# A change to a kernel

A Trainium2 kernel in raw Bass. Each change is traced through the code before it is run; then its result is given, and at the end why.

## The inputs

From the reference program:

~~~python
kernel_name = 'mk_xattn_ffn_d4_seqx_r8_bd74b4'
~~~

The reference program's inputs, by name, type and shape:

~~~text
x: float32 [16, 128, 128]
ctx_1024: float32 [16, 77, 128]
mask_BxSxS2_ik0: int32 [16, 128, 77]
mask_BxS2_bk0: bool [16, 77]
L0_xattn_W: float32 [128, 128]
L0_xattn_b: float32 [128]
L0_ffn_Wg: float32 [128, 8]
L0_ffn_bg: float32 [8]
L0_ffn_W1: float32 [8, 128, 128]
L0_ffn_b1: float32 [8, 128]
L0_ffn_W2: float32 [8, 128, 128]
L0_ffn_b2: float32 [8, 128]
L1_xattn_Wq: float32 [1024, 128]
L1_xattn_bq: float32 [1024]
L1_xattn_Wk: float32 [1024, 128]
L1_xattn_bk: float32 [1024]
L1_xattn_Wv: float32 [1024, 128]
L1_xattn_bv: float32 [1024]
L1_xattn_Wo: float32 [128, 1024]
L1_ffn_Wr: float32 [8, 128]
L1_ffn_br: float32 [8]
L1_ffn_W1: float32 [8, 512, 128]
L1_ffn_b1: float32 [8, 512]
L1_ffn_W2: float32 [8, 128, 512]
L1_ffn_b2: float32 [8, 128]
L1_ffn_ln_w: float32 [128]
L1_ffn_ln_b: float32 [128]
L2_xattn_Wq: float32 [128, 128]
L2_xattn_bq: float32 [128]
L2_xattn_Wk: float32 [128, 128]
L2_xattn_bk: float32 [128]
L2_xattn_Wv: float32 [128, 128]
L2_xattn_bv: float32 [128]
L2_ffn_U1: float32 [128, 32]
L2_ffn_V1: float32 [32, 512]
L2_ffn_b1: float32 [512]
L2_ffn_U2: float32 [512, 32]
L2_ffn_V2: float32 [32, 128]
L2_ffn_b2: float32 [128]
L3_xattn_kv_gate: float32 []
L3_xattn_gamma_media: float32 [128]
L3_xattn_beta_media: float32 [128]
L3_xattn_gamma_lat: float32 [128]
L3_xattn_beta_lat: float32 [128]
L3_xattn_Wq: float32 [128, 512]
L3_xattn_Wk: float32 [128, 512]
L3_xattn_Wv: float32 [128, 512]
L3_xattn_Wout: float32 [512, 128]
L3_ffn_ln1_g: float32 [128]
L3_ffn_ln1_b: float32 [128]
L3_ffn_ln2_g: float32 [128]
L3_ffn_ln2_b: float32 [128]
L3_ffn_wq: float32 [128, 128]
L3_ffn_bq: float32 [128]
L3_ffn_wk: float32 [128, 128]
L3_ffn_bk: float32 [128]
L3_ffn_wv: float32 [128, 128]
L3_ffn_bv: float32 [128]
L3_ffn_wo: float32 [128, 128]
L3_ffn_bo: float32 [128]
L3_ffn_gate_w: float32 [128, 8]
L3_ffn_gate_b: float32 [8]
L3_ffn_w1: float32 [8, 128, 512]
L3_ffn_b1: float32 [8, 512]
L3_ffn_w2: float32 [8, 512, 128]
L3_ffn_b2: float32 [8, 128]
~~~

## The kernel

This version passes the check below. Parts that the changes do not touch are left out, as marked.

~~~python
from contextlib import ExitStack
import numpy as np
import concourse.bass as bass
from concourse import mybir
F32 = mybir.dt.float32
I32 = mybir.dt.int32
U8 = mybir.dt.uint8
ALU = mybir.AluOpType
ACT = mybir.ActivationFunctionType
AX = mybir.AxisListType
P = 128
T = 16
J = 4
G = T // J
GT = J * P
KC = 77
E = 8
F = 512
FC = F // P
H1, D1 = 16, 64
C1 = H1 * D1 // P
H3, D3 = 8, 64
C3 = H3 * D3 // P
K3 = KC + P
HS, DS = 16, 8
RANK = 32
EPS = 1e-5
EPS_POST = 1e-12
NEG0 = -1000000.0
NEG3 = -1e30
LSW = P + HS
W_SMALL = [("ident", P), ("headmask", HS), ("l0_w", P), ("l0_b", 1), ("f0_wg", E), ("f0_bg", 1), ("f0_b1", E),
# ... lines 33 to 38 left out
W_ROWS = [("f1_lnw", P), ("f1_lnb", P), ("l2_bv", P), ("f2_b2", P), ("s_bv", P), ("s_bo", P)]
def columns(table):
    at, out = 0, {}
    for name, width in table:
        out[name] = (at, at + width)
        at += width
    return out, at
SMALL, N_SMALL = columns(W_SMALL)
ROWS, N_ROWS = columns(W_ROWS)
class Chain:
    def __init__(self, eng, sem):
        self.eng, self.sem, self.n = eng, sem, 0
    def link(self, ins):
        ins.then_inc(self.sem, 1)
        self.n += 1
    def after(self):
        self.eng.wait_ge(self.sem, self.n)
    def restart(self):
        self.after()
        self.eng.sem_clear(self.sem)
        self.n = 0
def build(nc, x_d, ctx_d, ctxT_d, mask0_d, mask3_d, small_d, rows_d, f0_d, l1_d, f1_d, l3_d, f3_d, out_d):
    with ExitStack() as ctx:
        def sb(name, shape, dt=F32):
            return ctx.enter_context(nc.sbuf_tensor(name, shape, dt))
        def sem(name):
            return ctx.enter_context(nc.semaphore(name))
        x_res = sb("x_res", [P, T * P])
        xl_res = sb("xl_res", [P, T * P])
        xnT = sb("xnT", [P, T * P])
        ctx_sb = sb("ctx_sb", [KC, T * (P + 1)])
        ctxT_sb = sb("ctxT_sb", [P, T * KC])
        mask0_sb = sb("mask0_sb", [P, T * KC], I32)
        mask3_sb = sb("mask3_sb", [P, T * KC], U8)
        small = sb("small", [P, N_SMALL])
        rows = sb("rows", [P, N_ROWS])
        f0_sb = sb("f0_sb", [P, 2 * E * P])
        w16_sb = sb("w16_sb", [P, 4 * 1024])
        w32_sb = sb("w32_sb", [P, 2 * E * F])
        cw = sb("cw", [P, J * E])
        big = sb("big", [P, 2 * FC * GT])
# ... lines 80 to 105 left out
        psum = ctx.enter_context(nc.psum_tensor("psum", [P, 8 * 512], F32))
        bank = [psum[:, i * 512:(i + 1) * 512] for i in range(8)]
        def W(name, rows_=P):
            a, b = SMALL[name]
            return small[0:rows_, a:b]
        def R(name):
            a, b = ROWS[name]
            return rows[:, a:b]
        ident = W("ident")
        unmask_f = mask0_sb[:, :].bitcast(F32)
        in_small, in_ctx, in_rows, in_masks = sem("in_small"), sem("in_ctx"), sem("in_rows"), sem("in_masks")
        in_x = [sem(f"in_x{q}") for q in range(G)]
        in_mask3 = sem("in_mask3")
        in_f0, in_w16, in_w32 = sem("in_f0"), sem("in_w16"), sem("in_w32")
        out_done = sem("out_done")
        consts_ready = sem("consts_ready")
        dve_order = sem("dve_order")
        pool_order = sem("pool_order")
        var_ready, rstd_ready = sem("var_ready"), sem("rstd_ready")
        xn_ready, xnt_psum, xnT_ready = sem("xn_ready"), sem("xnt_psum"), sem("xnT_ready")
        x_final = sem("x_final")
        madd_ready = sem("madd_ready")
        LN_PER = [1, 1, 1, 1, 2, 1, 2, 2, 1]
        LN_BASE = [G * sum(LN_PER[:i]) for i in range(len(LN_PER) + 1)]
        def toks(t, n=P):
            return bass.ds(t * n, n)
        def grp(t):
            return t.rearrange("p (j d) -> p j d", j=J)
# ... lines 134 to 150 left out
        def ln_pool(pool, n):
            pool.wait_ge(var_ready, n + 1)
            pool.tensor_tensor(rstd[:, :], ve[:, :], mhalf[:, :], ALU.pow).then_inc(rstd_ready, 1)
# ... lines 154 to 159 left out
            def x_stats():
                ln_stats_dve(dve, ch, x_g, EPS)
# ... lines 162 to 177 left out
        def tail_dve(dve, ch, p, g):
            for part in tail_parts_dve(dve, ch, p, g):
                part()
        def tail_pool(pool, p, g):
            for i in range(LN_PER[p]):
                ln_pool(pool, LN_BASE[p] + g * LN_PER[p] + i)
        def tail_pe(pe, p, g):
            pe.wait_ge(xn_ready, G * p + g + 1)
            pe.wait_ge(xnT_ready, G * p + g + 1)
            for j in range(J):
                ins = pe.transpose(bank[7][:, j * P:(j + 1) * P], xnG[:, j * P:(j + 1) * P], ident)
            ins.then_inc(xnt_psum, 1)
        def tail_act(act, p, g):
            act.wait_ge(xnt_psum, G * p + g + 2)
            gain = {6: "l3_gl", 7: "s_g1", 8: "s_g2"}.get(p)
            if gain:
                shift = {6: "l3_bl", 7: "s_b1", 8: "s_b2"}[p]
                ins = act.activation(xnT[:, toks(g, GT)], bank[7][:, :], ACT.Identity, bias=W(shift), scale=W(gain))
            else:
                ins = act.copy(xnT[:, toks(g, GT)], bank[7][:, :])
            ins.then_inc(xnT_ready, 1)
        def input_ready(eng, p, g):
            eng.wait_ge(xnT_ready, G * p + g + 2)
        def after(eng, semaphore, value):
            if not (isinstance(value, int) and value <= 0):
                eng.wait_ge(semaphore, value)
        class OneHead:
            def __init__(s, tag, p):
                s.tag, s.p = tag, p
                s.q_psum, s.q_ready = sem(f"{tag}_q_psum"), sem(f"{tag}_q_ready")
                s.k_psum, s.k_ready = sem(f"{tag}_k_psum"), sem(f"{tag}_k_ready")
                s.v_psum, s.v_ready = sem(f"{tag}_v_psum"), sem(f"{tag}_v_ready")
                s.s_psum, s.shift_ready, s.exp_ready = sem(f"{tag}_s_psum"), sem(f"{tag}_shift_ready"), sem(f"{tag}_exp_ready")
                s.pt_psum, s.pt_ready, s.o_psum = sem(f"{tag}_pt_psum"), sem(f"{tag}_pt_ready"), sem(f"{tag}_o_psum")
                s.ct_ready, s.o_used = sem(f"{tag}_ct_ready"), sem(f"{tag}_o_used")
# ... lines 213 to 215 left out
        def vrow(t, n):
            return ctx_sb[:, bass.ds(t * (P + 1), n)]
        def onehead_pe(pe, A, g, tail):
            first = A is A0
            if g is not G:
                input_ready(pe, A.p, g)
                after(pe, A.q_ready, g)
                pe.matmul(bank[0][:, :], W("l0_w") if first else W("l2_wq"), xnT[:, toks(g, GT)],
                          start=True, stop=True).then_inc(A.q_psum, 1)
                if not first:
                    pe.wait_ge(A.ct_ready, g + 1)
                    pe.matmul(bank[2][:, 0:J * KC], W("l2_wk"), ctxTg[:, :], start=True, stop=True).then_inc(A.k_psum, 1)
            if not (isinstance(g, int) and g == 0):
                pe.wait_ge(A.exp_ready, g)
                for j in range(J):
                    ins = pe.transpose(bank[4][0:KC, j * P:(j + 1) * P], ebuf[:, j * KC:(j + 1) * KC], ident)
                ins.then_inc(A.pt_psum, 1)
            if g is not G:
                pe.wait_ge(A.q_ready, g + 1)
                if not first:
                    pe.wait_ge(A.k_ready, g + 1)
                for j in range(J):
                    keys = ctxT_sb[:, bass.ds((g * J + j) * KC, KC)] if first else kT[:, j * KC:(j + 1) * KC]
                    ins = pe.matmul(bank[1][:, j * KC:(j + 1) * KC], qT1[:, j * P:(j + 1) * P], keys, start=True, stop=True)
                ins.then_inc(A.s_psum, 1)
            if not (isinstance(g, int) and g == 0):
                pe.wait_ge(A.pt_ready, g)
                if not first:
                    pe.wait_ge(A.v_ready, g)
                after(pe, A.o_used, g - 1)
                for j in range(J):
                    t = (g - 1) * J + j
                    vals = ctx_sb[0:KC, bass.ds(t * (P + 1), P + 1)] if first else kv[0:KC, j * (P + 1):(j + 1) * (P + 1)]
                    ins = pe.matmul(bank[5 + j // 2][:, (j % 2) * 256:(j % 2) * 256 + P + 1], pT[0:KC, j * P:(j + 1) * P],
                                    vals, start=True, stop=True)
                ins.then_inc(A.o_psum, 1)
            if g is not G and not first:
                after(pe, A.v_ready, g)
                for j in range(J):
                    ins = pe.matmul(bank[3][0:KC, j * P:(j + 1) * P], ctxTg[:, j * KC:(j + 1) * KC], W("l2_wv"),
                                    start=True, stop=True)
                ins.then_inc(A.v_psum, 1)
            tail()
        def onehead_act(act, A, g, tail):
            first = A is A0
            if g is not G:
                act.wait_ge(A.q_psum, g + 1)
                act.activation(qT1, bank[0][:, :], ACT.Identity, bias=W("l0_b") if first else W("l2_bq")).then_inc(A.q_ready, 1)
                if not first:
                    act.wait_ge(A.k_psum, g + 1)
                    act.activation(kT[:, 0:J * KC], bank[2][:, 0:J * KC], ACT.Identity, bias=W("l2_bk")).then_inc(A.k_ready, 1)
            if not (isinstance(g, int) and g == 0):
                act.wait_ge(A.pt_psum, g)
                act.copy(pT[0:KC, 0:GT], bank[4][0:KC, :]).then_inc(A.pt_ready, 1)
            if g is not G:
                act.wait_ge(A.shift_ready, g + 1)
                act.activation(ebuf[:, 0:J * KC], madd[:, :] if first else tmp[:, 0:J * KC], ACT.Exp,
                               scale=1.0 if first else float(P) ** -0.5).then_inc(A.exp_ready, 1)
            tail()
        def onehead_dve(dve, ch, A, g):
            first = A is A0
            if g is not G:
                dve.wait_ge(A.s_psum, g + 1)
                src = bank[1][:, 0:J * KC]
                if first:
                    ch.link(dve.scalar_tensor_tensor(out=tmp[:, 0:J * KC], in0=unmask_f[:, bass.ds(g * J * KC, J * KC)],
                                                     scalar=NEG0, in1=src, op0=ALU.mult, op1=ALU.add))
                    ch.after()
                    src = tmp[:, 0:J * KC]
                src = src.rearrange("p (j k) -> p j k", j=J)
                ch.link(dve.tensor_reduce(mx[:, 0:J], src, AX.X, ALU.max))
                ch.after()
                dst = (madd[:, :] if first else tmp[:, 0:J * KC]).rearrange("p (j k) -> p j k", j=J)
                dve.tensor_tensor(dst, src, mx[:, 0:J, None].to_broadcast((P, J, KC)), ALU.subtract).then_inc(A.shift_ready, 1)
            if not (isinstance(g, int) and g == 0):
                dve.wait_ge(A.o_psum, g)
                for i in range(2):
                    o = bank[5 + i][:, :].rearrange("p (j d) -> p j d", j=2)
                    ch.link(dve.reciprocal(rs[:, 2 * i:2 * i + 2, None], o[:, :, P:P + 1]))
                ch.after()
                for j in range(J):
                    xt = x_res[:, toks((g - 1) * J + j)]
                    ch.link(dve.scalar_tensor_tensor(out=xt, in0=bank[5 + j // 2][:, (j % 2) * 256:(j % 2) * 256 + P],
                                                     scalar=rs[:, j:j + 1], in1=xt, op0=ALU.mult, op1=ALU.add))
                ch.after()
                dve.sem_inc(A.o_used, 1)
            if g is not G and not first:
                dve.wait_ge(A.v_psum, g + 1)
                vals = kv[0:KC, 0:J * (P + 1)].rearrange("p (j d) -> p j d", j=J)
                ch.link(dve.memset(vals[:, :, P:P + 1], 1.0))
                dve.tensor_tensor(vals[:, :, 0:P], grp(bank[3][0:KC, :]),
                                  R("l2_bv")[0:KC, None, :].to_broadcast((KC, J, P)), ALU.add).then_inc(A.v_ready, 1)
                ch.after()
        def onehead_pool(pool, g):
            after(pool, A2.v_psum, g)
            pool.tensor_copy(ctxTg[:, :], ctxT_sb[:, bass.ds(g * J * KC, J * KC)]).then_inc(A2.ct_ready, 1)
        gl_psum, gl_ready, g_psum, cw_ready = sem("gl_psum"), sem("gl_ready"), sem("g_psum"), sem("cw_ready")
        gap_ready, gexp_ready = sem("gap_ready"), sem("gexp_ready")
        h_psum, hT_ready, y_psum, y_used = sem("h_psum"), sem("hT_ready"), sem("y_psum"), sem("y_used")
        cwg_ready, cwt_psum, cwT_ready = sem("cwg_ready"), sem("cwt_psum"), sem("cwT_ready")
        H_BANKS = 4
        class Experts:
            def __init__(s, k, p, fc, func, w, wg, bg, b1, b2, top):
                s.k, s.p, s.fc, s.func, s.w, s.wg, s.bg, s.b1, s.b2, s.top = k, p, fc, func, w, wg, bg, b1, b2, top
            def w1(s, e, c):
                return s.w[:, (e * s.fc + c) * P:(e * s.fc + c + 1) * P]
# ... lines 322 to 324 left out
        M0 = Experts(0, 1, 1, ACT.Gelu, f0_sb, "f0_wg", "f0_bg", "f0_b1", "f0_b2", 1)
        M1 = Experts(1, 3, FC, ACT.Gelu, w32_sb, "f1_wr", "f1_br", "f1_b1", "f1_b2", 2)
        M3 = Experts(2, 8, FC, ACT.Relu, w32_sb, "f3_wg", "f3_bg", "f3_b1", "f3_b2", 1)
        HT_BASE = {0: H_BANKS, 1: H_BANKS + G * E, 2: H_BANKS + G * E + G * E * FC}
        YJ = E + 1
# ... lines 330 to 342 left out
            def te(t):
                return t[:, :].rearrange("p (j e) -> p j e", j=J)
            def wide(v):
                return v[:, :, None].to_broadcast((P, J, E))
# ... lines 347 to 383 left out
        def route_pool(pool, g):
            pool.wait_ge(gap_ready, g + 1)
            pool.tensor_tensor(rv[3][:, :], euler[:, :], rv[2][:, :], ALU.pow).then_inc(gexp_ready, 1)
        def experts_pe(pe, M, g, tail):
            rhs = xnT[:, toks(g, GT)]
            n = E * M.fc
            def hidden(e, some=None):
                for c in some or range(M.fc):
                    k = e * M.fc + c
                    pe.wait_ge(hT_ready, HT_BASE[M.k] + g * n + k - H_BANKS + 1)
                    pe.matmul(bank[k % H_BANKS][:, :], M.w1(e, c), rhs, start=True, stop=True).then_inc(h_psum, 1)
            def y_job(i):
                after(pe, y_used, G * YJ * M.k + g * YJ + (i - 1 if i else 0))
                return bank[5 + i % 2]
            def biases():
                y = y_job(E)
                pe.wait_ge(cwT_ready, G * M.k + g + 1)
                for j in range(J):
                    ins = pe.matmul(y[:, j * P:(j + 1) * P], cwT[:, j * P:(j + 1) * P], W(M.b2, E), start=True, stop=True)
                ins.then_inc(y_psum, 1)
            def out(e):
                if M is M0 and e == 0 and isinstance(g, int):
                    pe.wait_ge(A0.o_used, G)
                y = y_job(e)
                pe.wait_ge(hT_ready, HT_BASE[M.k] + g * n + (e + 1) * M.fc)
                for j in range(J):
                    for c in range(M.fc):
                        at = ((e % 2) * M.fc + c) * GT + j * P
                        ins = pe.matmul(y[:, j * P:(j + 1) * P], big[:, at:at + P], M.w2(e, c),
                                        start=(c == 0), stop=(c == M.fc - 1))
                ins.then_inc(y_psum, 1)
            route_pe(pe, M, g)
            hidden(0)
            pe.wait_ge(gl_ready, G * M.k + g + 1)
            hidden(1, [0])
            route_back_pe(pe, M, g)
            if M.fc > 1:
                hidden(1, range(1, M.fc))
            for e in range(E):
                out(e)
                if e + 2 < E:
                    hidden(e + 2)
                if e == 2:
                    tail()
                if e == 3:
                    pe.wait_ge(cwg_ready, G * M.k + g + 1)
                    pe.wait_ge(xnT_ready, G * M.p + G + 1 + (0 if M is M3 else g))
                    for j in range(J):
                        ins = pe.transpose(bank[7][0:E, j * P:(j + 1) * P], cw[:, j * E:(j + 1) * E], ident)
                    ins.then_inc(cwt_psum, 1)
            biases()
        def experts_act(act, M, g, tail):
            n = E * M.fc
            def hidden(e):
                for c in range(M.fc):
                    k = e * M.fc + c
                    act.wait_ge(h_psum, HT_BASE[M.k] - H_BANKS + g * n + k + 1)
                    if c == 0:
                        after(act, y_psum, G * YJ * M.k + g * YJ + (e - 1 if e >= 2 else 0))
                    at = ((e % 2) * M.fc + c) * GT
                    act.activation(big[:, at:at + GT], bank[k % H_BANKS][:, :], M.func,
                                   bias=W(M.b1)[:, k:k + 1]).then_inc(hT_ready, 1)
            route_act(act, M, g)
            hidden(0)
            hidden(1)
            for e in range(2, E):
                hidden(e)
                if e == 4:
                    tail()
                if e == 5:
                    act.wait_ge(cwt_psum, G * M.k + g + 1)
                    act.copy(cwT[:, :], bank[7][0:E, :]).then_inc(cwT_ready, 1)
        def experts_dve(dve, ch, M, g):
            route_dve(dve, ch, M, g)
            w = cw[:, :].rearrange("p (j e) -> p j e", j=J)
            for i in range(YJ):
                n = G * YJ * M.k + g * YJ + i + 1
                dve.wait_ge(y_psum, n)
                y = bank[5 + i % 2]
                if i == 0:
                    dve.tensor_tensor(grp(acc[:, :]), grp(y[:, :]), w[:, :, 0:1].to_broadcast((P, J, P)),
                                      ALU.mult).then_inc(y_used, 1)
                    dve.wait_ge(y_used, n)
                elif i == E:
                    dve.tensor_tensor(acc[:, :], y[:, :], acc[:, :], ALU.add).then_inc(y_used, 1)
                    dve.wait_ge(y_used, n)
                else:
                    dve.tensor_tensor(grp(tmp[:, :]), grp(y[:, :]), w[:, :, i:i + 1].to_broadcast((P, J, P)),
                                      ALU.mult).then_inc(y_used, 1)
                    dve.wait_ge(y_used, n)
                    ch.link(dve.tensor_tensor(acc[:, :], acc[:, :], tmp[:, :], ALU.add))
                    ch.after()
            x_g = x_res[:, toks(g, GT)]
            xl_g = xl_res[:, toks(g, GT)]
            if M is M1:
                ch.link(dve.tensor_tensor(acc[:, :], acc[:, :], xl_g, ALU.add))
                ch.after()
                ln_stats_dve(dve, ch, grp(acc[:, :]), EPS_POST)
                ln_apply_dve(dve, ch, grp(acc[:, :]), grp(tmp[:, :]), LN_BASE[4] + g * LN_PER[4])
                for name, op in (("f1_lnw", ALU.mult), ("f1_lnb", ALU.add)):
                    ch.link(dve.tensor_tensor(grp(tmp[:, :]), grp(tmp[:, :]), R(name)[:, None, :].to_broadcast((P, J, P)), op))
                    ch.after()
                ch.link(dve.tensor_tensor(x_g, x_g, tmp[:, :], ALU.add))
                ch.after()
            else:
                ch.link(dve.tensor_tensor(x_g, x_g, acc[:, :], ALU.add))
                ch.after()
                if M is M3:
                    ch.link(dve.tensor_tensor(x_g, x_g, xl_g, ALU.add))
                    ch.after()
# ... lines 494 to 498 left out
        NJ = 2 * J
        LAST = NJ - 1
        class Heads:
            def __init__(s, k, p, nh, d, nk, scale, wo):
                s.k, s.p, s.nh, s.d, s.nk, s.scale, s.wo = k, p, nh, d, nk, scale, wo
                s.jh = nh // 2
                s.sl = s.jh // 2
                s.oc = nh * d // P
                s.slot = 1 if nk == P else 2
        HL1 = Heads(0, 2, H1, D1, KC, D1 ** -0.5, lambda c: w16_sb[:, 3072 + c * P:3072 + (c + 1) * P])
        HL3 = Heads(1, 6, H3, D3, K3, D3 ** -0.5, lambda c: w16_sb[:, 1536 + c * P:1536 + (c + 1) * P])
        HLS = Heads(2, 7, HS, DS, P, DS ** -0.5, lambda c: W("s_wo"))
        def e_slot(A, i):
            return ebuf[:, (i % 2) * 1024:(i % 2) * 1024 + A.jh * A.nk]
        def u_of(A, u):
            return (u % 2) * A.sl + u // 2 if A is HL3 else u
# ... lines 515 to 518 left out
            def __init__(s, pe, A, g):
                s.pe, s.A, s.g = pe, A, g
                s.nb = NJ * (G * A.k + g)
                s.tb = J * (G * A.k + g)
# ... lines 523 to 594 left out
            def tail_done(s):
                s.pe.wait_ge(xnT_ready, G * s.A.p + G + s.g + 1)
# ... lines 597 to 627 left out
            def __init__(s, act, A, g):
                s.act, s.A, s.g = act, A, g
                s.nb = NJ * (G * A.k + g)
                s.tb = J * (G * A.k + g)
# ... lines 632 to 674 left out
        class HeadsDVE:
            def __init__(s, dve, ch, A, g):
                s.dve, s.ch, s.A, s.g = dve, ch, A, g
                s.nb = NJ * (G * A.k + g)
                s.tb = J * (G * A.k + g)
            def tops(s, i):
                A = s.A
# ... lines 682 to 725 left out
            def step(s, i):
# ... lines 727 to 732 left out
                if i % 2 == 1 and i >= 3:
                    s.add_x(i // 2 - 1)
        def heads_pe(pe, A, g, tail, front, keys, values):
            for part in range(3):
                front(pe, g, part)
                if not (isinstance(g, int) and g == 0):
                    HeadsPE(pe, A, g - 1).step(LAST + part)
            keys(pe, g)
            h = HeadsPE(pe, A, g)
            h.scores(0)
            h.scores(1)
            values(pe, g)
            for i in range(LAST):
                h.step(i)
                if i == A.slot:
                    after(pe, w_used, h.tb)
                    tail()
        def heads_act(act, A, g, tail, front, keys, values):
            for part in range(3):
                front(act, g, part)
# ... lines 753 to 757 left out
            for i in range(LAST):
                h.step(i)
                if i == A.slot:
                    tail()
        def heads_end(h):
            for i in range(LAST, NJ + 2):
                h.step(i)
        def heads_dve(dve, ch, A, g, tail, l3_ahead=None):
# ... lines 766 to 773 left out
            for i in range(NJ + 2):
                if parts:
                    parts.pop(0)()
                if A is HLS and i % 2 == 0 and i // 2 + 1 < J:
                    ls_spread_dve(dve, g, i // 2 + 1)
                if A is HL3 and i == 4:
                    l3_ahead(g)
                h.step(i)
# ... lines 782 to 786 left out
        def no_keys(eng, g):
            pass
        l1_q_psum, l1_q_ready, l1_k_psum, l1_k_ready = sem("l1_q_psum"), sem("l1_q_ready"), sem("l1_k_psum"), sem("l1_k_ready")
        l1_v_psum, l1_v_ready, l1_ct_ready, l1_zero = sem("l1_v_psum"), sem("l1_v_ready"), sem("l1_ct_ready"), sem("l1_zero")
        NV = 2 * J
        L1_PARTS = [range(0, 4), range(4, 6), range(6, C1)]
        L3_PARTS = [range(0, 2), range(2, 3), range(3, C3)]
        def l1_front_pe(pe, g, part):
            if part == 0:
                input_ready(pe, 2, g)
                pe.wait_ge(l1_ct_ready, g + 1)
                after(pe, shift_ready, NJ * g)
            for c in L1_PARTS[part]:
                after(pe, l1_q_ready, g * C1 + c - 1)
                pe.matmul(bank[c % 2][:, :], w16_sb[:, c * P:(c + 1) * P], xnT[:, toks(g, GT)],
                          start=True, stop=True).then_inc(l1_q_psum, 1)
                after(pe, l1_k_ready, g * C1 + c - 1)
                pe.matmul(bank[2 + c % 2][:, 0:J * KC], w16_sb[:, 1024 + c * P:1024 + (c + 1) * P], ctxTg[:, :],
                          start=True, stop=True).then_inc(l1_k_psum, 1)
        def l1_keys_pe(pe, g):
            pe.wait_ge(l1_q_ready, (g + 1) * C1)
            pe.wait_ge(l1_k_ready, (g + 1) * C1)
        def l1_values_pe(pe, g):
            after(pe, pt_ready, NJ * g)
            for i in range(NV):
                after(pe, l1_v_ready, g * NV + i - 1)
                pe.matmul(bank[4 + i % 2][0:KC, :], ctxTg[:, (i // 2) * KC:(i // 2 + 1) * KC],
                          w16_sb[:, 2048 + (i % 2) * 512:2048 + (i % 2 + 1) * 512],
                          start=True, stop=True).then_inc(l1_v_psum, 1)
            pe.wait_ge(l1_v_ready, (g + 1) * NV)
        def l1_front_act(act, g, part):
            if part == 0 and isinstance(g, int):
                act.wait_ge(l1_zero, 1)
            for c in L1_PARTS[part]:
# ... lines 821 to 830 left out
        def l1_values_act(act, g, h):
            for i in range(NV):
                if i == NV // 2:
                    h.exps(0)
                act.wait_ge(l1_v_psum, g * NV + i + 1)
                act.copy(kv[0:KC, i * 512:(i + 1) * 512], bank[4 + i % 2][0:KC, :]).then_inc(l1_v_ready, 1)
            h.exps(1)
        def l1_front_pool(pool, g):
            after(pool, l1_v_psum, g * NV)
            pool.tensor_copy(ctxTg[:, :], ctxT_sb[:, bass.ds(g * J * KC, J * KC)]).then_inc(l1_ct_ready, 1)
        lr_p_psum, lr_p_ready, lr_h_psum, lr_h_ready = sem("lr_p_psum"), sem("lr_p_ready"), sem("lr_h_psum"), sem("lr_h_ready")
        lr_o_used = sem("lr_o_used")
        lr_q_psum, lr_q_ready, lr_o_psum = sem("lr_q_psum"), sem("lr_q_ready"), sem("lr_o_psum")
        def lowrank_pe(pe, g, tail):
            if g is not G:
                input_ready(pe, 5, g)
                pe.matmul(bank[0][0:RANK, :], W("f2_u1"), xnT[:, toks(g, GT)], start=True, stop=True).then_inc(lr_p_psum, 1)
            if not (isinstance(g, int) and g == 0):
                if isinstance(g, int) and g == 1:
                    pe.wait_ge(A2.o_used, G)
                pe.wait_ge(lr_h_ready, g * FC)
                for c in range(FC):
                    ins = pe.matmul(bank[5][0:RANK, :], W("f2_u2")[:, c * RANK:(c + 1) * RANK], big[:, c * GT:(c + 1) * GT],
                                    start=(c == 0), stop=(c == FC - 1))
                ins.then_inc(lr_q_psum, 1)
            if g is not G:
                pe.wait_ge(lr_p_ready, g + 1)
                for c in range(FC):
                    pe.matmul(bank[1 + c][:, :], W("f2_v1", RANK)[:, c * P:(c + 1) * P], kT[0:RANK, 0:GT],
                              start=True, stop=True).then_inc(lr_h_psum, 1)
            if not (isinstance(g, int) and g == 0):
                pe.wait_ge(lr_q_ready, g)
                after(pe, lr_o_used, g - 1)
                for j in range(J):
                    ins = pe.matmul(bank[6][:, j * P:(j + 1) * P], kT[0:RANK, GT + j * P:GT + (j + 1) * P], W("f2_v2", RANK),
                                    start=True, stop=True)
                ins.then_inc(lr_o_psum, 1)
            tail()
# ... lines 869 to 881 left out
        def lowrank_dve(dve, ch, g):
            x_g = x_res[:, toks(g, GT)]
            dve.wait_ge(lr_o_psum, g + 1)
            dve.tensor_tensor(x_g, bank[6][:, :], x_g, ALU.add).then_inc(lr_o_used, 1)
            dve.wait_ge(lr_o_used, g + 1)
            ch.link(dve.tensor_tensor(grp(x_g), grp(x_g), R("f2_b2")[:, None, :].to_broadcast((P, J, P)), ALU.add))
            ch.after()
# ... lines 889 to 893 left out
        def context_dve(dve, ch, g):
            src = ctx_sb[0:KC, bass.ds(g * J * (P + 1), J * (P + 1))].rearrange("p (j d) -> p j d", j=J)
            for j in range(J):
                ch.link(dve.bn_stats(st[0:KC, j, :], src[:, j, 0:P]))
            ch.after()
            for j in range(J):
                ch.link(dve.bn_aggr(mv[0:KC, j, :], st[0:KC, j, :]))
            ch.after()
            dve.tensor_scalar(ve[:, :], mv[:, :, 1], EPS, None, ALU.add).then_inc(cvar_ready, 1)
            dve.wait_ge(crstd_ready, g + 1)
            for j in range(J):
                ch.link(dve.tensor_scalar(src[:, j, 0:P], src[:, j, 0:P], mv[0:KC, j, 0:1], rstd[0:KC, j:j + 1],
                                          ALU.subtract, ALU.mult))
            ch.after()
# ... lines 908 to 915 left out
        def context_pool(pool, g):
            pool.wait_ge(cvar_ready, g + 1)
            pool.tensor_tensor(rstd[:, :], ve[:, :], mhalf[:, :], ALU.pow).then_inc(crstd_ready, 1)
        def l3_front_pe(pe, g, part):
            if part == 0:
                input_ready(pe, 6, g)
                after(pe, shift_ready, NJ * (G + g))
            for c in L3_PARTS[part]:
                pe.matmul(bank[c][:, :], w16_sb[:, c * P:(c + 1) * P], xnT[:, toks(g, GT)],
                          start=True, stop=True).then_inc(l3_q_psum, 1)
        def l3_keys_pe(pe, g):
            after(pe, pt_ready, NJ * (G + g))
            pe.wait_ge(l3_cn_ready, g + 1)
# ... lines 929 to 942 left out
            pe.wait_ge(l3_k_ready, (g + 1) * NK3)
        def l3_values_pe(pe, g):
            for i in range(2 * J):
                if i >= 2:
# ... lines 947 to 993 left out
        def ls_kx_pool(pool, g, tiles):
            for j in tiles:
                pool.wait_ge(s_psum, NJ * (2 * G + g) + 2 * (j - 1))
                dst = big[:, (j % 2) * 2048:(j % 2 + 1) * 2048].rearrange("p (h k) -> p h k", h=HS)
                pool.tensor_tensor(dst, kT[:, None, j * P:(j + 1) * P].to_broadcast((P, HS, P)),
                                   W("headmask")[:, :, None].to_broadcast((P, HS, P)), ALU.mult).then_inc(kx_ready, 1)
# ... lines 1000 to 1033 left out
        def ls_spread_dve(dve, g, j):
            if j == 0:
                dve.wait_ge(ls_v_used, g + 1)
                if isinstance(g, int):
                    dve.wait_ge(ls_zero, 2)
            after(dve, o_psum, NJ * (2 * G + g) + 2 * (j - 1))
# ... lines 1040 to 1044 left out
        def spread(slot):
            pitch = LSW + DS
            return bass.AP(slot.tensor, slot.offset, [list(slot.ap[0]), [pitch, HS], [1, DS]])
        def by_tile(t):
            return t.rearrange("p (t d) -> p t d", t=T)
        @block.sync
        def _(sp):
            for q in range(G):
                sp.dma_start(by_tile(x_res[:, :])[:, q * J:(q + 1) * J, :],
                             x_d[q * J:(q + 1) * J].rearrange("t p d -> p t d")).then_inc(in_x[q], 16)
            sp.dma_start(ctxT_sb[:, :], ctxT_d).then_inc(in_ctx, 16)
            sp.dma_start(by_tile(mask0_sb[:, :]), mask0_d.rearrange("t p k -> p t k")).then_inc(in_masks, 16)
            sp.dma_start(by_tile(ctx_sb[:, :])[:, :, 0:P], ctx_d.rearrange("t k d -> k t d")).then_inc(in_ctx, 16)
            sp.dma_start(rows[:, :], rows_d.to_broadcast((P, N_ROWS))).then_inc(in_rows, 16)
            sp.dma_start(mask3_sb[:, :], mask3_d.to_broadcast((P, T * KC))).then_inc(in_mask3, 16)
            sp.wait_ge(w_psum, J * G)
            sp.dma_start(w16_sb[:, 0:2048], l3_d).then_inc(in_w16, 16)
            sp.wait_ge(y_psum, 2 * G * YJ)
            sp.dma_start(w32_sb[:, :], f3_d).then_inc(in_w32, 16)
            for q in range(G):
                sp.wait_ge(x_final, q + 1)
                sp.dma_start(out_d[q * J:(q + 1) * J].rearrange("t p d -> p t d"),
                             by_tile(x_res[:, :])[:, q * J:(q + 1) * J, :]).then_inc(out_done, 16)
            sp.wait_ge(out_done, 16 * G)
        def groups(eng, body):
            body(0)
            with eng.Fori(1, G) as g:
                body(g)
        @block.gpsimd
        def _(pool):
            pool.memset(mhalf[:, :], -0.5)
            pool.memset(euler[:, :], float(np.exp(1.0)))
            for e in range(E):
                pool.memset(rank8[:, :].rearrange("p (t e) -> p t e", t=J)[:, :, e:e + 1], float(E - e))
            pool.memset(by_tile(ctx_sb[:, :])[:, :, P:P + 1], 1.0).then_inc(consts_ready, 1)
            pool.memset(mv[:, :, :], 1.0).then_inc(consts_ready, 1)
            pool.wait_ge(consts_ready, 2)
            for g in range(G):
                tail_pool(pool, 0, g)
            pool.wait_ge(in_masks, 16)
            pool.tensor_scalar(unmask_f, mask0_sb[:, :], -1.0, 1.0, ALU.mult, ALU.add).then_inc(madd_ready, 1)
            pool.wait_ge(in_mask3, 16)
            pool.tensor_scalar(mask3_f[:, :], mask3_sb[:, :], NEG3, None, ALU.mult).then_inc(madd_ready, 1)
            pool.memset(kT[:, :], 0.0).then_inc(l1_zero, 1)
            def ahead(p, front):
                front(pool, 0)
                if p == 3:
                    with pool.Fori(0, G) as g:
                        context_pool(pool, g)
                front(pool, 1)
                with pool.Fori(0, G - 2) as g:
                    front(pool, g + 2)
                    tail_pool(pool, p, g)
                tail_pool(pool, p, G - 2)
                tail_pool(pool, p, G - 1)
            def ls_pool(pool):
                ls_front_pool(pool, 0)
                ls_kx_pool(pool, 0, range(2))
                ls_zero_pool(pool)
                ls_kx_pool(pool, 0, range(2, J))
                with pool.Fori(1, G) as g:
                    ls_front_pool(pool, g)
                    ls_kx_pool(pool, g, range(2))
                    tail_pool(pool, 8, g - 1)
                    ls_kx_pool(pool, g, range(2, J))
                tail_pool(pool, 8, G - 1)
            groups(pool, lambda g: tail_pool(pool, 1, g))
            groups(pool, lambda g: tail_pool(pool, 2, g))
            ahead(3, l1_front_pool)
            groups(pool, lambda g: (route_pool(pool, g), tail_pool(pool, 4, g)))
            ahead(5, onehead_pool)
            groups(pool, lambda g: tail_pool(pool, 6, g))
            groups(pool, lambda g: tail_pool(pool, 7, g))
            ls_pool(pool)
        @block.vector
        def _(dve):
            ch = Chain(dve, dve_order)
            dve.wait_ge(consts_ready, 2)
            for g in range(G):
                dve.wait_ge(in_x[g], 16)
                tail_dve(dve, ch, 0, g)
            ch.restart()
            dve.wait_ge(madd_ready, 2)
            dve.wait_ge(in_rows, 16)
            def phase(p, body):
                def whole(g):
                    body(g)
                    if p < 9:
                        tail_dve(dve, ch, p, g)
                    ch.restart()
                groups(dve, whole)
            def phase_behind(p, body):
                body(0)
                ch.restart()
                with dve.Fori(1, G) as g:
                    body(g)
                    tail_dve(dve, ch, p, g - 1)
                    ch.restart()
                body(G)
                tail_dve(dve, ch, p, G - 1)
                ch.restart()
            def last(g):
                experts_dve(dve, ch, M3, g)
                dve.sem_inc(x_final, 1)
            def phase_heads(p, A):
                def none():
                    return []
                def tail(g):
                    if A is not HLS:
                        dve.wait_ge(w_used, J * (G * A.k + g + 1))
                    return tail_parts_dve(dve, ch, p, g)
                def ahead(g):
                    l3_gate_dve(dve, g + 1)
                    l3_context_dve(dve, g + 1)
                def last_context(g):
                    pass
                if A is HL3:
                    l3_gate_dve(dve, 0)
                    l3_context_dve(dve, 0)
                heads_dve(dve, ch, A, 0, none, ahead)
                ch.restart()
                with dve.Fori(1, G - 1) as g:
                    heads_dve(dve, ch, A, g, lambda: tail(g - 1), ahead)
                    ch.restart()
                heads_dve(dve, ch, A, G - 1, lambda: tail(G - 2), last_context)
                for part in tail(G - 1):
                    part()
                ch.restart()
            phase_behind(1, lambda g: onehead_dve(dve, ch, A0, g))
            phase(2, lambda g: experts_dve(dve, ch, M0, g))
            with dve.Fori(0, G) as g:
                context_dve(dve, ch, g)
                ch.restart()
            phase_heads(3, HL1)
            phase(4, lambda g: experts_dve(dve, ch, M1, g))
            phase_behind(5, lambda g: onehead_dve(dve, ch, A2, g))
            phase(6, lambda g: lowrank_dve(dve, ch, g))
            phase_heads(7, HL3)
            phase_heads(8, HLS)
            phase(9, last)
        def late_tails(eng, tail_of, pending, p, body, behind):
            def tail(g):
                return lambda: tail_of(eng, p, g)
            def none():
                pass
            body(0, pending)
            if behind:
                body(1, none)
                with eng.Fori(2, G) as g:
                    body(g, tail(g - 2))
                body(G, tail(G - 2))
                return tail(G - 1)
            with eng.Fori(1, G) as g:
                body(g, tail(g - 1))
            return tail(G - 1)
        @block.scalar
        def _(act):
            act.dma_start(small[:, :], small_d).then_inc(in_small, 16)
            act.dma_start(f0_sb[:, :], f0_d).then_inc(in_f0, 16)
            act.dma_start(w16_sb[:, :], l1_d).then_inc(in_w16, 16)
            act.dma_start(w32_sb[:, :], f1_d).then_inc(in_w32, 16)
            act.sem_inc(xnT_ready, 1)
            act.sem_inc(hT_ready, H_BANKS)
            act.wait_ge(in_small, 16)
            for g in range(G - 1):
                tail_act(act, 0, g)
            def heads(A, front, keys, values):
                return lambda g, tail: heads_act(act, A, g, tail, front, keys, values)
            def run(pending, p, body, behind=False, ends=None):
                pending = late_tails(act, tail_act, pending, p, body, behind)
                if ends:
                    ends()
                return pending
            t = lambda: tail_act(act, 0, G - 1)
            t = run(t, 1, lambda g, tail: onehead_act(act, A0, g, tail), True)
            t = run(t, 2, lambda g, tail: experts_act(act, M0, g, tail))
            t = run(t, 3, heads(HL1, l1_front_act, no_keys, l1_values_act), ends=lambda: heads_end(HeadsACT(act, HL1, G - 1)))
            t = run(t, 4, lambda g, tail: experts_act(act, M1, g, tail))
            t = run(t, 5, lambda g, tail: onehead_act(act, A2, g, tail), True)
            t = run(t, 6, lambda g, tail: lowrank_act(act, g, tail), True)
            t = run(t, 7, heads(HL3, l3_front_act, l3_keys_act, l3_values_act), ends=lambda: heads_end(HeadsACT(act, HL3, G - 1)))
            t = run(t, 8, heads(HLS, ls_front_act, no_keys, ls_values_act), ends=lambda: heads_end(HeadsACT(act, HLS, G - 1)))
            t = run(t, 9, lambda g, tail: experts_act(act, M3, g, tail if isinstance(g, int) else lambda: None))
        @block.tensor
        def _(pe):
            pe.sem_inc(xnt_psum, 1)
            pe.wait_ge(in_small, 16)
            for g in range(G - 1):
                tail_pe(pe, 0, g)
            pe.wait_ge(in_ctx, 32)
            pe.wait_ge(consts_ready, 2)
            def heads(A, front, keys, values):
                return lambda g, tail: heads_pe(pe, A, g, tail, front, keys, values)
            def run(pending, p, body, behind=False, ends=None, needs=None):
                if needs:
                    pe.wait_ge(*needs)
                pending = late_tails(pe, tail_pe, pending, p, body, behind)
                if ends:
                    ends()
                return pending
            t = lambda: tail_pe(pe, 0, G - 1)
            t = run(t, 1, lambda g, tail: onehead_pe(pe, A0, g, tail), True)
            t = run(t, 2, lambda g, tail: experts_pe(pe, M0, g, tail), needs=(in_f0, 16))
            t = run(t, 3, heads(HL1, l1_front_pe, l1_keys_pe, l1_values_pe), ends=lambda: heads_end(HeadsPE(pe, HL1, G - 1)), needs=(in_w16, 16))
            t = run(t, 4, lambda g, tail: experts_pe(pe, M1, g, tail), needs=(in_w32, 16))
            t = run(t, 5, lambda g, tail: onehead_pe(pe, A2, g, tail), True)
            t = run(t, 6, lambda g, tail: lowrank_pe(pe, g, tail), True)
            t = run(t, 7, heads(HL3, l3_front_pe, l3_keys_pe, l3_values_pe), ends=lambda: heads_end(HeadsPE(pe, HL3, G - 1)), needs=(in_w16, 32))
            t = run(t, 8, heads(HLS, ls_front_pe, ls_keys_pe, ls_values_pe), ends=lambda: heads_end(HeadsPE(pe, HLS, G - 1)))
            t = run(t, 9, lambda g, tail: experts_pe(pe, M3, g, tail if isinstance(g, int) else lambda: None), needs=(in_w32, 32))
def kernel(**inputs):
    import concourse.bacc as bacc
    from concourse.bass_utils import run_bass_kernel_spmd
    a = {k: np.asarray(v) for k, v in inputs.items()}
    def pad(m):
        m = m.reshape(m.shape[0], -1)
        return np.concatenate([m, np.zeros((P - m.shape[0], m.shape[1]), m.dtype)], 0)
    def chunks(v):
        return v.reshape(-1, P).T
    head = np.zeros((P, HS), np.float32)
    head[np.arange(P), np.arange(P) // DS] = 1.0
    pieces = {
        "ident": np.eye(P, dtype=np.float32), "headmask": head,
        "l0_w": a["L0_xattn_W"].T, "l0_b": a["L0_xattn_b"][:, None],
        "f0_wg": a["L0_ffn_Wg"], "f0_bg": a["L0_ffn_bg"][:, None], "f0_b1": a["L0_ffn_b1"].T, "f0_b2": a["L0_ffn_b2"],
        "l1_bq": chunks(a["L1_xattn_bq"]), "l1_bk": chunks(a["L1_xattn_bk"]), "l1_bv": chunks(a["L1_xattn_bv"]),
        "f1_wr": a["L1_ffn_Wr"].T, "f1_br": a["L1_ffn_br"][:, None], "f1_b1": chunks(a["L1_ffn_b1"].reshape(-1)),
        "f1_b2": a["L1_ffn_b2"],
        "l2_wq": a["L2_xattn_Wq"].T, "l2_bq": a["L2_xattn_bq"][:, None], "l2_wk": a["L2_xattn_Wk"].T,
        "l2_bk": a["L2_xattn_bk"][:, None], "l2_wv": a["L2_xattn_Wv"].T,
        "f2_u1": a["L2_ffn_U1"], "f2_v1": a["L2_ffn_V1"], "f2_b1": chunks(a["L2_ffn_b1"]),
        "f2_u2": a["L2_ffn_U2"].reshape(FC, P, RANK).transpose(1, 0, 2), "f2_v2": a["L2_ffn_V2"],
        "l3_gm": a["L3_xattn_gamma_media"][:, None], "l3_bm": a["L3_xattn_beta_media"][:, None],
        "l3_gl": a["L3_xattn_gamma_lat"][:, None], "l3_bl": a["L3_xattn_beta_lat"][:, None],
        "l3_gate": np.repeat(a["L3_xattn_kv_gate"].reshape(1, 1), P, 0),
        "s_g1": a["L3_ffn_ln1_g"][:, None], "s_b1": a["L3_ffn_ln1_b"][:, None],
        "s_g2": a["L3_ffn_ln2_g"][:, None], "s_b2": a["L3_ffn_ln2_b"][:, None],
        "s_wq": a["L3_ffn_wq"], "s_bq": a["L3_ffn_bq"][:, None], "s_wk": a["L3_ffn_wk"], "s_bk": a["L3_ffn_bk"][:, None],
        "s_wv": a["L3_ffn_wv"], "s_wo": a["L3_ffn_wo"],
        "f3_wg": a["L3_ffn_gate_w"], "f3_bg": a["L3_ffn_gate_b"][:, None], "f3_b1": chunks(a["L3_ffn_b1"].reshape(-1)),
        "f3_b2": a["L3_ffn_b2"],
    }
    small = np.concatenate([pad(pieces[name]) for name, _ in W_SMALL], 1)
    rows = np.concatenate([a[k].reshape(1, -1) for k in ("L1_ffn_ln_w", "L1_ffn_ln_b", "L2_xattn_bv",
                                                         "L2_ffn_b2", "L3_ffn_bv", "L3_ffn_bo")], 1)
    def inner(m):
        return m.transpose(1, 0, 2).reshape(P, -1)
    f0 = np.concatenate([inner(a["L0_ffn_W1"]), inner(a["L0_ffn_W2"])], 1)
    l1 = np.concatenate([a["L1_xattn_Wq"].T, a["L1_xattn_Wk"].T, a["L1_xattn_Wv"].T,
                         inner(a["L1_xattn_Wo"].T.reshape(C1, P, P))], 1)
    f1 = np.concatenate([inner(a["L1_ffn_W1"].transpose(0, 2, 1)),
                         inner(a["L1_ffn_W2"].transpose(0, 2, 1).reshape(E * FC, P, P))], 1)
    l3 = np.concatenate([a["L3_xattn_Wq"], a["L3_xattn_Wk"], a["L3_xattn_Wv"],
                         inner(a["L3_xattn_Wout"].reshape(C3, P, P))], 1)
    f3 = np.concatenate([inner(a["L3_ffn_w1"]), inner(a["L3_ffn_w2"].reshape(E * FC, P, P))], 1)
    arrays = {
        "x": a["x"], "ctx": a["ctx_1024"], "ctxT": a["ctx_1024"].transpose(2, 0, 1).reshape(P, T * KC),
        "mask0": a["mask_BxSxS2_ik0"], "mask3": a["mask_BxS2_bk0"].reshape(1, T * KC),
        "small": small, "rows": rows, "f0": f0, "l1": l1, "f1": f1, "l3": l3, "f3": f3,
    }
    nc = bacc.Bacc("TRN2", target_bir_lowering=False, num_devices=1)
    feeds, args = {}, []
    for name, arr in arrays.items():
        arr = np.ascontiguousarray(arr)
        feeds[f"in_{name}"] = arr
        args.append(nc.dram_tensor(f"in_{name}", arr.shape, mybir.dt.from_np(arr.dtype), kind="ExternalInput").ap())
    args.append(nc.dram_tensor("out_x", (T, P, P), F32, kind="ExternalOutput").ap())
    build(nc, *args)
    r = run_bass_kernel_spmd(nc, [feeds], core_ids=[0])
    return r.results[0]["out_x"]
~~~

## The check

Each version is built for the chip and then run in the instruction-level simulator with its race detector on. The run must end, and the outputs must be finite and agree with the reference within bounds. A version can fail by a data race, a semaphore race, a deadlock, NaN or inf, wrong values, a read of memory that it has not written, or a refusal by the build. The simulator fills memory that was never written with NaN and refuses most reads of bytes that still belong to an earlier tile.

## Change 1, to the kernel above

~~~diff
--- before.py
+++ after.py
@@ -45,6 +45,7 @@
     return out, at
 SMALL, N_SMALL = columns(W_SMALL)
 ROWS, N_ROWS = columns(W_ROWS)
+N_FIRST = SMALL["f0_wg"][0]
 class Chain:
     def __init__(self, eng, sem):
         self.eng, self.sem, self.n = eng, sem, 0
@@ -113,7 +114,8 @@
             return rows[:, a:b]
         ident = W("ident")
         unmask_f = mask0_sb[:, :].bitcast(F32)
-        in_small, in_ctx, in_rows, in_masks = sem("in_small"), sem("in_ctx"), sem("in_rows"), sem("in_masks")
+        in_small, in_rest, in_ctxT = sem("in_small"), sem("in_rest"), sem("in_ctxT")
+        in_ctx, in_rows, in_masks = sem("in_ctx"), sem("in_rows"), sem("in_masks")
         in_x = [sem(f"in_x{q}") for q in range(G)]
         in_mask3 = sem("in_mask3")
         in_f0, in_w16, in_w32 = sem("in_f0"), sem("in_w16"), sem("in_w32")
@@ -242,6 +244,9 @@
                 pe.wait_ge(A.pt_ready, g)
                 if not first:
                     pe.wait_ge(A.v_ready, g)
+                elif isinstance(g, int) and g == 1:
+                    pe.wait_ge(in_ctx, 16)
+                    pe.wait_ge(consts_ready, 2)
                 after(pe, A.o_used, g - 1)
                 for j in range(J):
                     t = (g - 1) * J + j
@@ -1052,11 +1057,14 @@
             for q in range(G):
                 sp.dma_start(by_tile(x_res[:, :])[:, q * J:(q + 1) * J, :],
                              x_d[q * J:(q + 1) * J].rearrange("t p d -> p t d")).then_inc(in_x[q], 16)
-            sp.dma_start(ctxT_sb[:, :], ctxT_d).then_inc(in_ctx, 16)
-            sp.dma_start(by_tile(mask0_sb[:, :]), mask0_d.rearrange("t p k -> p t k")).then_inc(in_masks, 16)
-            sp.dma_start(by_tile(ctx_sb[:, :])[:, :, 0:P], ctx_d.rearrange("t k d -> k t d")).then_inc(in_ctx, 16)
+                if q == 0:
+                    sp.dma_start(by_tile(mask0_sb[:, :]), mask0_d.rearrange("t p k -> p t k")).then_inc(in_masks, 16)
+            sp.dma_start(small[:, N_FIRST:], small_d[:, N_FIRST:]).then_inc(in_rest, 16)
             sp.dma_start(rows[:, :], rows_d.to_broadcast((P, N_ROWS))).then_inc(in_rows, 16)
+            sp.dma_start(f0_sb[:, :], f0_d).then_inc(in_f0, 16)
             sp.dma_start(mask3_sb[:, :], mask3_d.to_broadcast((P, T * KC))).then_inc(in_mask3, 16)
+            sp.dma_start(w16_sb[:, :], l1_d).then_inc(in_w16, 16)
+            sp.dma_start(w32_sb[:, :], f1_d).then_inc(in_w32, 16)
             sp.wait_ge(w_psum, J * G)
             sp.dma_start(w16_sb[:, 0:2048], l3_d).then_inc(in_w16, 16)
             sp.wait_ge(y_psum, 2 * G * YJ)
@@ -1087,7 +1095,6 @@
             pool.tensor_scalar(mask3_f[:, :], mask3_sb[:, :], NEG3, None, ALU.mult).then_inc(madd_ready, 1)
             pool.memset(kT[:, :], 0.0).then_inc(l1_zero, 1)
             def ahead(p, front):
-                front(pool, 0)
                 if p == 3:
                     with pool.Fori(0, G) as g:
                         context_pool(pool, g)
@@ -1108,9 +1115,12 @@
                     tail_pool(pool, 8, g - 1)
                     ls_kx_pool(pool, g, range(2, J))
                 tail_pool(pool, 8, G - 1)
+            l1_front_pool(pool, 0)
             groups(pool, lambda g: tail_pool(pool, 1, g))
             groups(pool, lambda g: tail_pool(pool, 2, g))
             ahead(3, l1_front_pool)
+            pool.wait_ge(l1_v_psum, G * NV)
+            onehead_pool(pool, 0)
             groups(pool, lambda g: (route_pool(pool, g), tail_pool(pool, 4, g)))
             ahead(5, onehead_pool)
             groups(pool, lambda g: tail_pool(pool, 6, g))
@@ -1124,8 +1134,7 @@
                 dve.wait_ge(in_x[g], 16)
                 tail_dve(dve, ch, 0, g)
             ch.restart()
-            dve.wait_ge(madd_ready, 2)
-            dve.wait_ge(in_rows, 16)
+            dve.wait_ge(madd_ready, 1)
             def phase(p, body):
                 def whole(g):
                     body(g)
@@ -1177,8 +1186,10 @@
                 ch.restart()
             phase_heads(3, HL1)
             phase(4, lambda g: experts_dve(dve, ch, M1, g))
+            dve.wait_ge(in_rows, 16)
             phase_behind(5, lambda g: onehead_dve(dve, ch, A2, g))
             phase(6, lambda g: lowrank_dve(dve, ch, g))
+            dve.wait_ge(madd_ready, 2)
             phase_heads(7, HL3)
             phase_heads(8, HLS)
             phase(9, last)
@@ -1199,10 +1210,9 @@
             return tail(G - 1)
         @block.scalar
         def _(act):
-            act.dma_start(small[:, :], small_d).then_inc(in_small, 16)
-            act.dma_start(f0_sb[:, :], f0_d).then_inc(in_f0, 16)
-            act.dma_start(w16_sb[:, :], l1_d).then_inc(in_w16, 16)
-            act.dma_start(w32_sb[:, :], f1_d).then_inc(in_w32, 16)
+            act.dma_start(small[:, 0:N_FIRST], small_d[:, 0:N_FIRST]).then_inc(in_small, 16)
+            act.dma_start(ctxT_sb[:, :], ctxT_d).then_inc(in_ctxT, 16)
+            act.dma_start(by_tile(ctx_sb[:, :])[:, :, 0:P], ctx_d.rearrange("t k d -> k t d")).then_inc(in_ctx, 16)
             act.sem_inc(xnT_ready, 1)
             act.sem_inc(hT_ready, H_BANKS)
             act.wait_ge(in_small, 16)
@@ -1217,6 +1227,7 @@
                 return pending
             t = lambda: tail_act(act, 0, G - 1)
             t = run(t, 1, lambda g, tail: onehead_act(act, A0, g, tail), True)
+            act.wait_ge(in_rest, 16)
             t = run(t, 2, lambda g, tail: experts_act(act, M0, g, tail))
             t = run(t, 3, heads(HL1, l1_front_act, no_keys, l1_values_act), ends=lambda: heads_end(HeadsACT(act, HL1, G - 1)))
             t = run(t, 4, lambda g, tail: experts_act(act, M1, g, tail))
@@ -1231,27 +1242,26 @@
             pe.wait_ge(in_small, 16)
             for g in range(G - 1):
                 tail_pe(pe, 0, g)
-            pe.wait_ge(in_ctx, 32)
-            pe.wait_ge(consts_ready, 2)
+            pe.wait_ge(in_ctxT, 16)
             def heads(A, front, keys, values):
                 return lambda g, tail: heads_pe(pe, A, g, tail, front, keys, values)
-            def run(pending, p, body, behind=False, ends=None, needs=None):
-                if needs:
-                    pe.wait_ge(*needs)
+            def run(pending, p, body, behind=False, ends=None, needs=()):
+                for semaphore, value in needs:
+                    pe.wait_ge(semaphore, value)
                 pending = late_tails(pe, tail_pe, pending, p, body, behind)
                 if ends:
                     ends()
                 return pending
             t = lambda: tail_pe(pe, 0, G - 1)
             t = run(t, 1, lambda g, tail: onehead_pe(pe, A0, g, tail), True)
-            t = run(t, 2, lambda g, tail: experts_pe(pe, M0, g, tail), needs=(in_f0, 16))
-            t = run(t, 3, heads(HL1, l1_front_pe, l1_keys_pe, l1_values_pe), ends=lambda: heads_end(HeadsPE(pe, HL1, G - 1)), needs=(in_w16, 16))
-            t = run(t, 4, lambda g, tail: experts_pe(pe, M1, g, tail), needs=(in_w32, 16))
+            t = run(t, 2, lambda g, tail: experts_pe(pe, M0, g, tail), needs=[(in_rest, 16), (in_f0, 16)])
+            t = run(t, 3, heads(HL1, l1_front_pe, l1_keys_pe, l1_values_pe), ends=lambda: heads_end(HeadsPE(pe, HL1, G - 1)), needs=[(in_w16, 16)])
+            t = run(t, 4, lambda g, tail: experts_pe(pe, M1, g, tail), needs=[(in_w32, 16)])
             t = run(t, 5, lambda g, tail: onehead_pe(pe, A2, g, tail), True)
             t = run(t, 6, lambda g, tail: lowrank_pe(pe, g, tail), True)
-            t = run(t, 7, heads(HL3, l3_front_pe, l3_keys_pe, l3_values_pe), ends=lambda: heads_end(HeadsPE(pe, HL3, G - 1)), needs=(in_w16, 32))
+            t = run(t, 7, heads(HL3, l3_front_pe, l3_keys_pe, l3_values_pe), ends=lambda: heads_end(HeadsPE(pe, HL3, G - 1)), needs=[(in_w16, 32)])
             t = run(t, 8, heads(HLS, ls_front_pe, ls_keys_pe, ls_values_pe), ends=lambda: heads_end(HeadsPE(pe, HLS, G - 1)))
-            t = run(t, 9, lambda g, tail: experts_pe(pe, M3, g, tail if isinstance(g, int) else lambda: None), needs=(in_w32, 32))
+            t = run(t, 9, lambda g, tail: experts_pe(pe, M3, g, tail if isinstance(g, int) else lambda: None), needs=[(in_w32, 32)])
 def kernel(**inputs):
     import concourse.bacc as bacc
     from concourse.bass_utils import run_bass_kernel_spmd
~~~

### Trace

1. The diff, in order.
   - `N_FIRST` is the start column of `f0_wg` in `small`, after ident, headmask, `l0_w` and `l0_b`.
   - Semaphores `in_rest` and `in_ctxT` are new. `in_ctx` now counts one DMA.
   - `onehead_pe` waits `in_ctx` 16 and `consts_ready` 2 at g == 1 for A0.
   - The sync queue now carries mask0 after x group 0, then the rest of `small`, rows, f0, mask3, w16 and w32.
   - Pool: `front(pool, 0)` leaves `ahead`. `l1_front_pool(pool, 0)` moves before the tails of phase 1, and `onehead_pool(pool, 0)` goes behind `l1_v_psum >= G * NV`.
   - Vector: the start waits only for `madd_ready` 1. `in_rows` is waited before phase 5, and `madd_ready` 2 before HL3.
   - Scalar: it now loads the first part of `small`, ctxT and ctx, and waits `in_rest` before M0.
   - Tensor: it waits `in_ctxT` 16 at the start, and `needs` becomes a list with `in_rest` before M0.

2. The split of `small`. The scalar DMA writes columns 0:N_FIRST and the sync DMA writes N_FIRST onward, so they are disjoint. Phase 0 transposes use ident, and A0 uses `l0_w` on PE and `l0_b` on ACT. All lie below N_FIRST and sit behind `in_small` 16. From M0 on, PE has waited `in_rest` 16 through `needs`, and ACT has its own wait. The pending ACT tail in M0 belongs to phase 1 and takes no gain, so it needs no later column. Route bodies are left out, but PE and ACT hold the wait before entering them.

3. The key and value context. A0's scores read `ctxT_sb` on PE after `pe.wait_ge(in_ctxT, 16)`. Values read `ctx_sb` with its ones column first at g = 1, in the call `body(1, none)`. There g is a Python integer, so the `elif` emits both waits. Trips g = 2, 3 and G follow on the same queue. The ctx DMA writes columns 0:P of each tile and the Pool memset writes column P, so they do not overlap. `context_dve` comes after `o_psum` of the last A0 group, which follows PE's wait, so it is ordered.

4. Weights. f0 raises `in_f0` to 16 and PE waits for it before M0. The first w16 load raises `in_w16` to 16. The second is issued after `w_psum >= J * G` = 16, which only PE work behind the first wait can reach, so the wait for 32 cannot be met early. w32 is the same through `y_psum >= 2 * G * YJ` = 72, and PE's `in_w32` 16 precedes M1.

5. Pool's first new instruction. `l1_front_pool(pool, 0)` calls `after(pool, l1_v_psum, 0)`. The value is the integer 0, so no wait is emitted. It then issues `pool.tensor_copy(ctxTg[:, :], ctxT_sb[:, bass.ds(0, J * KC)])`, reading 308 columns of `ctxT_sb`. Who orders that read behind the DMA `act.dma_start(ctxT_sb[:, :], ctxT_d).then_inc(in_ctxT, 16)`?
   - Pool's earlier waits are `consts_ready` 2, `var_ready` 1 to 4, `in_masks` 16 and `in_mask3` 16.
   - `consts_ready` is Pool's own, and the mask semaphores come from other DMAs on the sync queue.
   - `var_ready` 4 comes from Vector's phase 0 statistics, behind `in_x[3]`. Even if the unseen tail parts wait for PE's or ACT's earlier transposes, PE's tails for g = 0, 1, 2 are all issued before `pe.wait_ge(in_ctxT, 16)`. ACT never waits for `in_ctxT`.
   - So no printed chain carries `in_ctxT` to Pool. The DMA page of the Trainium skill says that only the full completion count shows that all the data landed, and that placement on the same queue or engine is no substitute for waiting for it.

6. Could the old place have hidden this? Before the change the same copy stood after the phase 1 and 2 tails. Their `var_ready` values need Vector results from PE's A0 matmuls, which followed `in_ctx` 32. The move drops exactly that chain. The copy and the DMA write are therefore unordered on every schedule, even where the DMA happens to finish earlier.

7. The other Pool move. `pool.wait_ge(l1_v_psum, G * NV)` waits for 32. PE's last value matmul of g = 3 follows every k matmul reading `ctxTg`, and MATMULs complete in order. Overwriting `ctxTg` for A2 is safe. `front(pool, 1)` in `ahead(5)` still waits `A2.v_psum` 1. In `ahead(3)`, group 1 waits `l1_v_psum` NV = 8, which needs PE's group 0. That depends on `l1_ct_ready` 1, already raised, so no cycle appears.

8. Vector's waits. `madd_ready` 1 is met by the first of the two Pool increments, which marks `unmask_f`, the operand A0 needs. `mask3_f` belongs to HL3 behind `madd_ready` 2. Its unseen reader lies in the heads bodies.

9. Rows. `dve.wait_ge(in_rows, 16)` now follows `phase(4, ...)`. Does phase 4 read `rows`? `experts_dve` for M1 runs `for name, op in (("f1_lnw", ALU.mult), ("f1_lnb", ALU.add))` with `R(name)`, which is `rows[:, a:b]`. That is in phase 4, at g = 0 already. PE's `in_w32` 16 comes from a later DMA on the same sync queue. No wait on `in_rows` itself precedes the read.

10. Nature of the failure. Both sources are probably long landed when read: ctxT is early in the scalar queue, while Pool waits for the late mask3. Rows are read phases later. Values would then be right, leaving the race detector to report the missing order. A read of unwritten bytes is the less likely form.

11. Forecast: Pool's copy of `ctxT_sb` is met first, with Vector's read of `rows` in M1 behind it. The `ctxT_sb` pair lacks ordering on every schedule. The expected result is a data race reported on the ctxT load against the Pool copy.

Verdict before the run: it fails with a data race (chance of passing: 3 in 100).

### Result

The version failed with a data race.

~~~text
RaceCondition: Single-core race (core 0)
READ(ctxT_sb) without proper synchronization with prior op WRITE(ctxT_sb) that updates in_ctxT to 16, but this READ only waited on in_ctxT >= 0. The prior op is SDMA packets on HWDGE queue of Activation (qActDynamicHW) engines 0,1,2,3,4,5,6,7,8,9,10,11,12,13,14,15 (#1 on engine 0).
Prior Instruction I-3102 : ACT DMACopy out=[dt.float32@ctxT_sb_set:[[1232, 128], [1, 1232]]] in=[dt.float32@in_ctxT_set:[[1232, 128], [1, 1232]]] queue=qActDynamicHW mode=Copy oob_is_err=True cce_op=AluOpType.bypass single_packet=False ant_dge_precooked=True  update:S[in_ctxT]+=16
Current Instruction I-104 :  PL TensorCopy out=[dt.float32@ctxTg_set:[[308, 128], [1, 308]]] in=[dt.float32@ctxT_sb_set:[[1232, 128], [1, 308]]]  update:S[l1_ct_ready]++1
~~~

## Trying a fix

Step 5 found this fault: the READ is I-104, Pool's copy into `ctxTg`, with `in_ctxT` >= 0; the WRITE is I-3102, the Activation-queue load of `ctxT_sb` raising it to 16. Pool needs that wait. Step 9's `rows` read gets `in_rows` 16 before phase 4.

~~~diff
--- before.py
+++ after.py
@@ -1116,4 +1116,5 @@
                     ls_kx_pool(pool, g, range(2, J))
                 tail_pool(pool, 8, G - 1)
+            pool.wait_ge(in_ctxT, 16)
             l1_front_pool(pool, 0)
             groups(pool, lambda g: tail_pool(pool, 1, g))
@@ -1186,6 +1187,6 @@
                 ch.restart()
             phase_heads(3, HL1)
+            dve.wait_ge(in_rows, 16)
             phase(4, lambda g: experts_dve(dve, ch, M1, g))
-            dve.wait_ge(in_rows, 16)
             phase_behind(5, lambda g: onehead_dve(dve, ch, A2, g))
             phase(6, lambda g: lowrank_dve(dve, ch, g))
~~~

Each of the two semaphores counts one DMA, so 16 is its full completion and orders the read behind the whole load. Neither load waits for Pool or Vector, so no deadlock is added. The remaining risk is a fault the first hid: the early copy writes `ctxTg`, whose declaration is left out, and it would race if that memory were shared with phases 1 or 2. That seems unlikely. Chance of passing: 82 in 100.

The patched version failed with a data race.

~~~text
PsumBankConflict: PSUM bank conflict (core 0): PE WRITE(psum) and the earlier DVE READ(psum) both use PSUM bank 5, partitions 0-31, and nothing orders them: the earlier instruction is DVE instruction #270 and engine PE is only synchronized with DVE instructions through #266. Two engines may not access one 2048-byte PSUM bank within the same 32-partition quadrant at the same time, reads included and whether or not their bytes overlap (here partitions 0-127 on DVE and 0-76 on PE): the bank is one single-ported RAM per partition and the hardware does not arbitrate. On trn2 the NEFF runs to completion and NRT reports TRAINIUM_NC_ERROR_TYPE_PSUM_COLLISION (NRT_EXEC_COMPLETED_WITH_ERR, code 1004), a colliding read can return corrupted data and a colliding Activation or DVE write is mostly dropped; measured for every pairing of a PE write, an Activation read or write and a DVE read or write in one block, clean across quadrants and across banks. Order the two with a semaphore wait, or put them on different banks. (neuron-cc's scheduler fences such pairs, in a pass concourse does not run; Til
~~~

### A second try, on top of the first

The first fault is gone; one it hid shows. The message, cut at "Til", sets PE's write to bank 5, partitions 0-76, beside DVE read #270, PE being synchronized through #266. The write fits `l1_values_pe` at i = 1, with KC = 77 rows. The read fits M0's bias sum, i = E = 8, bank 5 + 8 % 2; `biases()` waited only for `y_used` 34, the i = 6 read. Formerly `l1_ct_ready` 1 followed Pool's phase 2 tails, whose last `var_ready` follows that read. Moving `l1_front_pool(pool, 0)` cut this chain. PE must wait for DVE's last M0 group before HL1: `xn_ready` 12 covers both y reads and the LN behind them. A2 is guarded: its bank 5 writes follow `v_ready`.

~~~diff
--- before.py
+++ after.py
@@ -1257,5 +1257,5 @@
             t = run(t, 1, lambda g, tail: onehead_pe(pe, A0, g, tail), True)
             t = run(t, 2, lambda g, tail: experts_pe(pe, M0, g, tail), needs=[(in_rest, 16), (in_f0, 16)])
-            t = run(t, 3, heads(HL1, l1_front_pe, l1_keys_pe, l1_values_pe), ends=lambda: heads_end(HeadsPE(pe, HL1, G - 1)), needs=[(in_w16, 16)])
+            t = run(t, 3, heads(HL1, l1_front_pe, l1_keys_pe, l1_values_pe), ends=lambda: heads_end(HeadsPE(pe, HL1, G - 1)), needs=[(in_w16, 16), (xn_ready, 3 * G)])
             t = run(t, 4, lambda g, tail: experts_pe(pe, M1, g, tail), needs=[(in_w32, 16)])
             t = run(t, 5, lambda g, tail: onehead_pe(pe, A2, g, tail), True)
~~~

The pending phase 2 tail already expects `xn_ready` 12, so that count is reached; PE now takes it before any HL1 matmul. DVE's last tail needs at most PE's transposes of group 2, issued within M0's group 3, and Pool's phase 2 tails, which precede `ahead(3)`. A cycle is therefore unlikely. What remains is another order that the early copies removed in left-out lines, or a shared buffer. Chance of passing: 83 in 100.

The patched version passed the check.

The check no longer reports either fault; the patched version was not run on a chip. It cures them but adds order. "PE must wait for DVE's last M0 group before HL1" is too strong: of the printed HL1 writes of group 0 only those to `bank[4 + i % 2]` touch a bank of that group's last y reads, and `y_used` 36 before `l1_values_pe`'s loop at g = 0 would cover them. The banks that `h.scores` writes before that loop are in left-out lines. The patch gives up overlap of HL1's first front with that group. The lines that raise `xn_ready` are left out, so that its 12 follows the y reads and the LN rests on them. The `in_rows` hunk is untested alone.

## Why change 1 failed

Two rules decide. The Trainium skill's DMA page says that only the full completion increment shows that the data has landed. Its PSUM page says that two engines may not use one bank and quadrant at once, reads included. Before the change, PE's `in_ctx` 32 and Pool's late place on the queue supplied both orders. A chip has no order for the `ctxT_sb` pair either, so a late load would give wrong keys and values in HL1; the late wait on mask3 makes that unlikely in time.

The trace in hindsight. The forecast was right. Step 5 decided it, with the reported pair; step 6 gave the true earlier protection. Step 9's pair, `rows` read in M1 before `in_rows`, was named by no message; the patched version waits before phase 4. The trace missed a fault, which the second run showed: step 7 judged only `ctxTg` and cycles, not the readers of bank 5 that `l1_ct_ready` used to imply were done. Step 8's reader of `mask3_f` rests on left-out lines.

To carry over. When an instruction is hoisted to an earlier place on its queue, list every order the old place gave it and its semaphore's waiters: the load of its source, and every earlier access, in PSUM or SBUF, that its increment used to imply was done. When a load's wait is moved later, find by name the first reader of each buffer on every engine.
